# A change to a kernel

A Trainium2 kernel in raw Bass. Each change is traced through the code before it is run; then its result is given, and at the end why.

## The inputs

From the reference program:

~~~python
kernel_name = 'mk_early_fusion_d1_tok_img768_r4_62c36d'
~~~

The reference program's inputs, by name, type and shape:

~~~text
x: float32 [4, 32, 128, 128]
txt: float32 [4, 128, 192]
L0_tok_conv_w: float32 [128, 32, 8, 8]
L0_tok_conv_b: float32 [128]
L0_tok_ln1_g: float32 [2, 128]
L0_tok_ln1_b: float32 [2, 128]
L0_tok_qkv_w: float32 [2, 128, 1536]
L0_tok_out_w: float32 [2, 512, 128]
L0_tok_out_b: float32 [2, 128]
L0_tok_ln2_g: float32 [2, 128]
L0_tok_ln2_b: float32 [2, 128]
L0_tok_ff1_w: float32 [2, 128, 512]
L0_tok_ff1_b: float32 [2, 512]
L0_tok_ff2_w: float32 [2, 512, 128]
L0_tok_ff2_b: float32 [2, 128]
L0_tok_lnf_g: float32 [128]
L0_tok_lnf_b: float32 [128]
L0_tok_head_w: float32 [128, 192]
L0_tok_head_b: float32 [192]
L0_attn_g: float32 [512, 512]
L0_attn_attention_mask: float32 [1, 512]
L0_attn_Wq: float32 [192, 192]
L0_attn_bq: float32 [192]
L0_attn_Wv: float32 [192, 192]
L0_attn_bv: float32 [192]
L0_ffn_norm_scale: float32 [192]
L0_ffn_gate_w: float32 [16, 192]
L0_ffn_gate_b: float32 [16]
L0_ffn_mlp1_w: float32 [16, 768, 192]
L0_ffn_mlp1_b: float32 [16, 768]
L0_ffn_mlp2_w: float32 [16, 192, 384]
L0_ffn_mlp2_b: float32 [16, 192]
~~~

## The kernel

This version passes the check below. Parts that the changes do not touch are left out, as marked.

~~~python
import concourse.bass as bass
from concourse import mybir
from contextlib import ExitStack
import math
P = 128
NB, NPIX, D, KT = 4, 256, 128, 16
NT_IMG = NB * NPIX // P
LAYERS, INNER, HD, MLP = 2, 512, 64, 512
NPAIR = INNER // P
C, NH, DH = 192, 12, 16
NT = 12
KEYB = 12
QS = 1536
CB = C - P
QG = 4
QW = QS // QG
STK = 52
STKW = 64
ROW2 = 64
E, TOPK, FF = 16, 4, 384
BUCKET = QS + P
BIAS_BANK = (3, 4, 5, 0, 1, 2)
SPARE = E * BUCKET
MT = (TOPK * QS - E) // P + E
NSPARE = MT - TOPK * NT
COMB = C + CB
TOKEN = COMB + E
RW = TOKEN + 1
NW = 4
W1C = 2 * FF + FF
HROW = P // 2
DUMP = NT * P
LANE = [("conv", 0)]
# ... lines 34 to 36 left out
FIRST_LANE = LANE + [("S0", 0), ("S1", 0), ("S2", 0)]
TEXT_LANE = [("N", 0), ("PT", 0), ("PP", 0)]
CLOSE = [("PT", 0, 0), ("PP", 0, None), ("D2", 1, 3), ("H", 0, 1), ("T", LAYERS, 2), ("PP", 0, 0), ("T", LAYERS, 3),
         ("PT", 0, 1), ("H", 0, 2), ("H", 0, 3), ("S0", 0, 0), ("PP", 0, 1), ("PT", 0, 2), ("PT", 0, 3),
         ("S1", 0, 0), ("S2", 0, 0), ("PP", 0, 2), ("PP", 0, 3)]
def schedule():
    lanes = [(len(LANE) - 5 + i, TEXT_LANE, None, (6 * i + 2, 6 * i + 5)) for i in range(2)]
    lanes += [(b, LANE if b else FIRST_LANE, b, (3 * b, 3 * b + 1)) for b in range(NB)]
    order = [(*lane[slot - start], b, tiles) for slot in range(len(LANE) + NB - 1)
             for start, lane, b, tiles in lanes if 0 <= slot - start < len(lane)]
    order[1:3] = [order[2], order[1]]
    names = [job[:3] for job in order]
    begin = names.index(("PP", 0, None), names.index(("PP", 0, None)) + 1)
    named = dict(zip(names[begin:], order[begin:]))
    order[begin:] = [named[name] for name in CLOSE]
    return order
NORMS = ("conv", "C", "D2", "H", "N")
ACC_JOBS = {"conv": 2, "A": 2, "K": 1, "C": 2, "D2": 2, "H": 2}
ACT_JOBS = {"T": 1, "A": 2, "D1": 2, "PT": 1, "PP": 2}
TOK_ACC, TOK_ACT = [sum(_jobs.get(_s, 0) for _s, *_ in schedule()) for _jobs in (ACC_JOBS, ACT_JOBS)]
def fusion_kernel(nc, patches, conv_w, cols, rows, qkv_w, out_w, ff1_w, ff2_w, head_w, txt,
                  wqv_a, wqv_b, gate_a, gate_b, nscale, w1_a, w1_b, w2, b2, out, xs):
    f32, f16, i32, u32 = mybir.dt.float32, mybir.dt.float16, mybir.dt.int32, mybir.dt.uint32
    ALU, ACT, AX = mybir.AluOpType, mybir.ActivationFunctionType, mybir.AxisListType
    ctx = ExitStack()
    with ctx:
        def sb(name, shape, dt=f32):
            return ctx.enter_context(nc.sbuf_tensor(name, shape, dt))
        def sem(name):
            return ctx.enter_context(nc.semaphore(name))
        ps = ctx.enter_context(nc.psum_tensor("ps", [P, 8 * 512], f32))
        def bank(i):
            return ps[:, i * 512:(i + 1) * 512]
        big = sb("big", [P, E * 2 * 768 + E * 3 * C])
        at = [0]
        def carve(n):
            at[0] += n
            return big[:, at[0] - n:at[0]]
# ... lines 75 to 96 left out
        xt = [carve(RW) for _ in range(NW)]
# ... lines 98 to 124 left out
        over = mid[:, 128:128 + E * NT].rearrange("p (e t) -> p e t", e=E)
# ... lines 126 to 130 left out
        w_all = mid[:, 6720:6720 + MT]
# ... lines 132 to 134 left out
        glu = [mid[:, 896 + i * FF:1280 + i * FF] for i in range(2)]
        lin = [mid[:, 1664 + i * FF:2048 + i * FF] for i in range(2)]
        sig = [mid[:, 2432 + i * FF:2816 + i * FF] for i in range(2)]
        prod = [mid[:, 3200 + i * FF:3584 + i * FF] for i in range(2)]
        actv = [mid[:, 3968 + i * FF:4352 + i * FF] for i in range(2)]
        yt = [mid[:, 5504 + i * C:5696 + i * C] for i in range(NW)]
        v_dram = nc.dram_tensor("v_dram", (QS, C), f32, kind="Internal").ap()
        w1_cat = nc.dram_tensor("w1_cat", (E * P, W1C), f32, kind="Internal").ap()
        odd_sum = nc.dram_tensor("odd_sum", (DUMP + P, C), f32, kind="Internal").ap()
# ... lines 144 to 206 left out
        consts_ready = sem("consts_ready")
# ... lines 208 to 239 left out
        h_done, glu_ready, lin_ready, sig_ready = sem("h_done"), sem("glu_ready"), sem("lin_ready"), sem("sig_ready")
        prod_ready, actv_ready = sem("prod_ready"), sem("actv_ready")
        y_psum, y_sb = sem("y_psum"), sem("y_sb")
        y_ready2, y_out = sem("y_ready2"), [sem("y_out0"), sem("y_out1")]
        zero_sums, sums_joined = sem("zero_sums"), sem("sums_joined")
# ... lines 245 to 248 left out
        NCONST = 17
        def head_base(n):
            return 4 * n - 6 if not isinstance(n, int) or n >= 2 else 1
        def held_wait(eng, s, value):
            if not isinstance(value, int):
                value = eng.snap(value)
                eng.wait_ge(consts_ready, NCONST)
            eng.wait_ge(s, value)
        class Chain:
            def __init__(self, eng, s):
                self.eng, self.sem, self.base, self.n = eng, s, 0, 0
            def __call__(self, ins, held=False):
                self.n += 1
                ins.then_inc(self.sem, 1)
                (held_wait if held else type(self.eng).wait_ge)(self.eng, self.sem, self.base + self.n)
            def rebase(self, base):
                self.base, self.n = base, 0
        DVE_STEPS = 23
        POOL_STEPS = 2
        block = ctx.enter_context(nc.Block())
        @block.sync
        def _(sp):
# ... lines 271 to 298 left out
            def stacks(n, par):
                sp.wait_ge(stack_ready, n + 1)
                if n >= 2:
                    sp.wait_ge(scores_ready, (n - 1) * KEYB)
                sp.dma_start_transpose(out=keysT[par].rearrange("c (h n) -> c h n", n=P), in_=key_flat).then_inc(stack_in, 16)
                sp.dma_start_transpose(out=qrysT[par][:, 0:8 * P].rearrange("c (j n) -> c j n", n=P),
                                       in_=qry_flat).then_inc(stack_in, 16)
# ... lines 306 to 344 left out
            def load_weights(j, q):
                if not isinstance(j, int) or j >= NW:
                    sp.wait_ge(h_done, j * 2 - (2 * NW - 2))
                row = sp.value_load(exrow_i[0:1, bass.ds(j, 1)], min_val=0, max_val=(E - 1) * P)
                sp.dma_start(w1_tile[q], w1_cat[bass.ds(row, P), :]).then_inc(w1_in[q], 16)
            def load_rows(j, q):
                if not isinstance(j, int) or j >= NW:
                    sp.wait_ge(x_read, j - (NW - 1))
                    sp.wait_ge(x_copied, j - (NW - 1))
                row = sp.value_load(row_i[0:1, bass.ds(j, 1)], min_val=0, max_val=SPARE + (NSPARE - 1) * P)
                sp.dma_start(xt[q], xs[bass.ds(row, P), :]).then_inc(x_in[q], 16)
            load_weights(0, 0)
            for k in range(2):
                sp.wait_ge(rows_out[k], 16 * (TOPK * NT // 2 + 1))
            for j in range(NW):
                load_rows(j, j)
                if j + 1 < NW:
                    load_weights(j + 1, j + 1)
            with sp.Fori(1, MT // NW) as i:
                for q in range(NW):
                    load_rows(i * NW + q, q)
                    load_weights(i * NW + q, q)
            for j in range(MT // NW * NW, MT):
                load_rows(j, j % NW)
                load_weights(j, j % NW)
        @block.gpsimd
        def _(pool):
            step = Chain(pool, pool_step)
            nc.gpsimd.memset(ident[:], 0.0).then_inc(consts_ready, 1)
            nc.gpsimd.memset(ones[:], 1.0).then_inc(consts_ready, 1)
            nc.gpsimd.memset(ones16[:], 1.0).then_inc(consts_ready, 1)
            pool.wait_ge(consts_ready, 3)
            nc.gpsimd.affine_select(out=ident[:], in_=ident[:], compare_op=ALU.not_equal, fill=1.0, base=0,
                                    pattern=[[-1, P]], channel_multiplier=1).then_inc(consts_ready, 1)
            nc.gpsimd.affine_select(out=tri[:], in_=ones16[:], compare_op=ALU.is_gt, fill=0.0, base=0,
                                    pattern=[[1, P]], channel_multiplier=-1).then_inc(consts_ready, 1)
            nc.gpsimd.memset(zero_rows[:], 0.0).then_inc(consts_ready, 1)
            nc.gpsimd.memset(phalf[:], 0.5).then_inc(consts_ready, 1)
            nc.gpsimd.memset(nhalf[:], -0.5).then_inc(consts_ready, 1)
            nc.gpsimd.memset(mid[:, 2048:4096], 0.0).then_inc(consts_ready, 1)
            nc.gpsimd.memset(seen[:], 0.0).then_inc(consts_ready, 1)
            nc.gpsimd.memset(euler[:], math.e).then_inc(consts_ready, 1)
            for dst, pat, per_partition in ((iota_e, [[1, E]], 0), (bucket0, [[BUCKET, E]], 0), (token_no, [[P, NT]], 1)):
                nc.gpsimd.iota(dst[:], pattern=pat, base=0, channel_multiplier=per_partition,
                               allow_small_or_imprecise_dtypes=True).then_inc(consts_ready, 1)
            for i, dst in enumerate((*hnT[0], tT)):
                pool.wait_ge(consts_ready, NCONST - 3 + i)
                nc.gpsimd.memset(dst[CB:CB + 1, P:2 * P], 1.0).then_inc(consts_ready, 1)
            pool.wait_ge(consts_ready, NCONST)
            step(nc.gpsimd.iota(zero_rows[:, TOKEN:RW].bitcast(u32), pattern=[[0, 1]], base=DUMP, channel_multiplier=1))
            for k in range(2):
# ... lines 396 to 399 left out
            def ln_rstd(i, n):
                pool.wait_ge(mv_ready, i + 1)
                v, m, r = vps[i % 2], mv[i % 2], rstd[i % 2]
                step(nc.gpsimd.tensor_scalar(v[:, 0:n], m[:, 0:n, 1], 1e-5, None, ALU.add))
                nc.gpsimd.tensor_tensor(r[:, 0:n], v[:, 0:n], nhalf[:, 0:n], ALU.pow).then_inc(rstd_ready, 1)
            def norm_root(n):
                pool.wait_ge(ss_ready, n + 1)
                nc.gpsimd.tensor_tensor(nrm[:], ss[:], phalf[:, 0:NH], ALU.pow).then_inc(nrm_ready, 1)
            norms, qs, jobs = 0, 0, 0
            for stage, l, b, tiles in schedule():
# ... lines 410 to 412 left out
                if stage == "PT" and tiles[0] == 2:
                    pool.wait_ge(acc_taken, ctx_jobs)
                    nc.gpsimd.memset(key_both[:, :, :, 50:52], -0.5).then_inc(consts_ready, 1)
                    nc.gpsimd.memset(key_both[:, :, :, STK:STKW], 0.0).then_inc(consts_ready, 1)
                    nc.gpsimd.memset(qry_tok[:, :, STK:STKW], 0.0).then_inc(consts_ready, 1)
                    nc.gpsimd.memset(qry_more[:, :, STK:P], 0.0).then_inc(consts_ready, 1)
                    nc.gpsimd.memset(qry_tok[:, :, 48:50], -0.5).then_inc(consts_ready, 1)
                    for i, t in enumerate(hnT[1]):
                        pool.wait_ge(consts_ready, NCONST + 5 + i)
                        nc.gpsimd.memset(t[CB:CB + 1, P:2 * P], 1.0).then_inc(consts_ready, 1)
                    pool.wait_ge(consts_ready, NCONST + 7)
                if stage == "S0":
                    norm_root(0)
# ... lines 426 to 434 left out
                if stage == "Q":
                    for t in (2 * b, 2 * b + 1):
# ... lines 437 to 439 left out
                        nc.gpsimd.tensor_tensor(v, v, qrec[:, t, :].unsqueeze(2).broadcast_to([P, 8, HD]),
                                                ALU.mult).then_inc(qnorm_ready, 1)
                if stage in NORMS:
                    ln_rstd(norms, 2)
# ... lines 444 to 450 left out
            def head_v(n, r):
                nc.gpsimd.tensor_copy(vhead[r][:, :, 0:DH], v_perm[:, :, bass.ds(n * DH, DH)]).then_inc(vhead_ready, 1)
            def route(r):
                pool.wait_ge(onrm_ready, r + 1)
                hr = h_res[:, bass.ds(r, 1), :].rearrange("p a c -> p (a c)")
                nc.gpsimd.tensor_tensor(hr, hr, o_nrm[:], ALU.add).then_inc(h_ready, 1)
            def route2(r):
                held_wait(pool, lmv_ready, r + 1)
                step(nc.gpsimd.tensor_scalar(vps[0][:, 0:1], mv[0][:, 0, 1:2], 1e-5, None, ALU.add))
                nc.gpsimd.tensor_tensor(rstd[0][:, 0:1], vps[0][:, 0:1], nhalf[:, 0:1], ALU.pow).then_inc(lrstd_ready, 1)
                held_wait(pool, ms_ready, r + 1)
                step(nc.gpsimd.tensor_scalar(mse[:], ms[:], 1.0 / C, 1e-5, ALU.mult, ALU.add))
                nc.gpsimd.tensor_tensor(rms[:], mse[:], nhalf[:, 0:1], ALU.pow).then_inc(rms_ready, 1)
            def base_add(r):
                hr = h_res[:, bass.ds(r, 1), :].rearrange("p a c -> p (a c)")
                nc.gpsimd.tensor_tensor(hr, hr, ln[:], ALU.add).then_inc(base_ready, 1)
            def weights(r):
                held_wait(pool, gd_ready, r + 1)
                nc.gpsimd.tensor_tensor(wexp[:], euler[:], gd[:], ALU.pow).then_inc(wexp_ready, 1)
            def scatter(r, par):
                held_wait(pool, slots_ready, r + 1)
                for k in range(TOPK):
                    nc.gpsimd.indirect_dma_start(
                        xs[:, :], bass.IndirectOffsetOnAxis(ap=slot_u[par][:, k:k + 1], axis=0),
                        t_row[par][:], None).then_inc(rows_out[par], 16)
            def pool_head(n, par, old=True, prep2=True):
                pool.wait_ge(oacc_ready, n)
                head_v(n + 1, 1 - par)
                if old:
                    weights(n - 2)
                if prep2:
                    norm_root(n + 2)
                route(n - 1)
                route2(n - 1)
                base_add(n - 1)
                if old:
                    scatter(n - 2, par)
# ... lines 488 to 493 left out
            before = step.n
            with pool.Fori(0, 4) as i:
                for p in (0, 1):
                    step.rebase(i * (2 * POOL_STEPS) + (before + POOL_STEPS * p))
                    pool_head(i * 2 + (2 + p), p)
                    assert step.n == POOL_STEPS, step.n
            step.rebase(before + 8 * POOL_STEPS)
            pool_head(NT - 2, 0, prep2=False)
            nc.gpsimd.iota(edges, pattern=[[P, NT]], base=0, channel_multiplier=0,
                           allow_small_or_imprecise_dtypes=True).then_inc(plan_consts, 1)
            route(NT - 2)
            weights(NT - 3)
            route2(NT - 2)
            base_add(NT - 2)
            scatter(NT - 3, 1)
            weights(NT - 2)
            route(NT - 1)
            route2(NT - 1)
            scatter(NT - 2, 0)
            weights(NT - 1)
            base_add(NT - 1)
            scatter(NT - 1, 1)
            def expert(j, r, before=None):
                if before is not None:
                    pool.wait_ge(y_out[r], before)
                pool.wait_ge(sig_ready, j + 1)
                pool.wait_ge(prod_ready, j + 1)
                if not isinstance(j, int) or j >= 2:
                    pool.wait_ge(y_psum, j - 1)
                nc.gpsimd.tensor_tensor(actv[r], prod[r], sig[r], ALU.mult).then_inc(actv_ready, 1)
            def add_rows(j, q, before):
                r = q % 2
                if before is not None:
                    pool.wait_ge(y_out[r], before)
                held_wait(pool, y_ready2, j + 1)
                nc.gpsimd.indirect_dma_start(
                    sums[r], bass.IndirectOffsetOnAxis(ap=tok_idx[q], axis=0), yt[q], None,
                    compute_op=ALU.add).then_inc(y_out[r], 16)
            expert(0, 0)
            expert(1, 1)
            expert(2, 0)
            pool.wait_ge(out_init, 16)
            add_rows(0, 0, None)
            expert(3, 1)
            pool.wait_ge(zero_sums, 16)
            add_rows(1, 1, None)
            expert(4, 0)
            add_rows(2, 2, 16)
            expert(5, 1)
            add_rows(3, 3, 16)
            with pool.Fori(1, MT // NW) as i:
                for q in range(NW):
                    expert(i * NW + (q + 2), q % 2, i * 32 + q // 2 * 16)
                    add_rows(i * NW + q, q, None)
            expert(MT - 1, 0)
            for j in range(MT // NW * NW, MT):
                add_rows(j, j % NW, j // 2 * 16)
            pool.wait_ge(y_out[0], 16 * (MT // 2 + 1))
            pool.wait_ge(y_out[1], 16 * (MT // 2))
            pool.dma_start(out[0:DUMP, :].rearrange("(a b) c -> a (b c)", b=6),
                           odd_sum[0:DUMP, :].rearrange("(a b) c -> a (b c)", b=6),
                           max_dma_last_dim=4608, accum_op=ALU.add).then_inc(sums_joined, 16)
            pool.wait_ge(sums_joined, 16)
        @block.tensor
        def _(pe):
            acc, acts, kts = [0], [0], [0]
            def acc_job():
                if acc[0] >= 2:
                    pe.wait_ge(acc_taken, acc[0] - 1)
                acc[0] += 1
                return bank((acc[0] - 1) % 2)
            def act_job():
                if acts[0] >= 2:
                    pe.wait_ge(act_taken, acts[0] - 1)
                acts[0] += 1
                return bank(2 + (acts[0] - 1) % 2)
            b7 = bank(7)
            pe.wait_ge(consts_ready, NCONST)
            trks, trqs, ctxws = 0, 0, 0
            norms, qs, pts = 0, 0, 0
            norm_of, t_job, kt_of, v_job, trk_of, trq_of, ctx_job, ctxw_of, hid_job, pt_of, half_of = ({} for _ in range(11))
            for stage, l, b, tiles in schedule():
                mine = (2 * b, 2 * b + 1) if b is not None else ()
                if stage == "conv" and b < 2:
                    tile = [acc_job()[:, 0:D] for s in range(2)]
# ... lines 579 to 712 left out
                if stage == "PP":
                    pe.wait_ge(small_in, 16 * 9)
                    pe.wait_ge(consts_ready, NCONST + 7)
                    pe.wait_ge(act_taken, pt_of[tiles])
                    for s in range(2):
# ... lines 718 to 723 left out
            SETS = [ps[:, 0:QS], ps[:, QS:2 * QS]]
            oacc = bank(6)
            def scores(n_par, kb, s):
                if s is not None:
                    pe.wait_ge(probs_ready, s)
                for c, row, q0 in ((0, 0, 0), (2, ROW2, 256), (1, 0, 512)):
                    last = nc.tensor.matmul(SETS[kb % 2][:, c * 512:(c + 1) * 512],
                                            keysT[n_par][row:row + STK, kb * P:(kb + 1) * P],
                                            qrysT[n_par][row:row + STK, q0:q0 + 512], start=True, stop=True,
                                            tile_position=(row, 0))
                last.then_inc(scores_ready, 1)
            def weighted(n, par, kb):
                if kb == 0:
                    pe.wait_ge(vhead_ready, n + 1)
                    pe.wait_ge(oacc_ready, n)
                pe.wait_ge(probs_ready, n * KEYB + (kb + 1))
                for g in range(QG):
                    last = nc.tensor.matmul(oacc[32 * g:32 * g + 32, 0:QW], vhead[par][:, kb, :],
                                            probs[kb % 4][:, g * QW:(g + 1) * QW], start=(kb == 0),
                                            stop=(kb == KEYB - 1), tile_position=(0, 32 * g))
                last.then_inc(probs_used, 1)
            def out_transpose(r, job):
                pe.wait_ge(tr_taken, job)
                pe.wait_ge(oacc_ready, r + 1)
                for c in range(3):
                    last = nc.tensor.transpose(b7[:, c * P:(c + 1) * P], o_acc[:, c * P:(c + 1) * P], ident[:])
                last.then_inc(tr_ready, 1)
            def t_transpose(r, par, job):
                pe.wait_ge(tr_taken, job)
                pe.wait_ge(t_ready, r + 1)
                nc.tensor.transpose(b7[:, 0:P], t_row[par][:, 0:P], ident[:])
                nc.tensor.transpose(b7[0:CB, P:2 * P], t_row[par][:, P:C], ident[:]).then_inc(tr_ready, 1)
            def logits(job):
                pe.wait_ge(tr_taken, job)
                nc.tensor.matmul(b7[:, 0:E], tT[:, 0:P], gatea_sb[:], start=True, stop=False)
                nc.tensor.matmul(b7[:, 0:E], tT[0:CB + 1, P:2 * P], gateb_sb[:], start=False, stop=True).then_inc(tr_ready, 1)
            def ranks(r, job):
                pe.wait_ge(tr_taken, job)
                pe.wait_ge(mask_ready, r + 1)
                nc.tensor.matmul(b7[:, 0:E], tri[:], mask[:], start=True, stop=False)
                nc.tensor.matmul(b7[:, 0:E], ones16[:], seen[:], start=False, stop=True).then_inc(tr_ready, 1)
            def counts(job):
                pe.wait_ge(tr_taken, job)
                pe.wait_ge(slots_ready, NT)
                nc.tensor.matmul(b7[:, 0:E], ones16[:], seen[:], start=True, stop=True).then_inc(tr_ready, 1)
# ... lines 769 to 771 left out
                def ahead(kb):
                    if kb < KEYB:
                        scores(par, kb, n * KEYB + (kb - 1))
                    elif not last:
                        scores(1 - par, kb - KEYB, n * KEYB + (kb - 1))
# ... lines 777 to 823 left out
            def weighted_bias(pair):
                for s in range(2):
                    t = 2 * pair + s
                    last = nc.tensor.matmul(bank(BIAS_BANK[pair])[:, s * C:s * C + C], combT[:, t * P:(t + 1) * P], b2_sb,
                                            start=True, stop=True)
                last.then_inc(bias_psum, 1)
# ... lines 830 to 854 left out
            def x_transpose(j, q, n_loaded):
                pe.wait_ge(x_in[q], n_loaded)
                o = bank(7 * (q % 2))
                nc.tensor.transpose(o[:, 0:P], xt[q][:, 0:P], ident[:])
                nc.tensor.transpose(o[:, P:2 * P], xt[q][:, P:2 * P], ident[:]).then_inc(x_read, 1)
            def mlp1(j, q, n_loaded, narrow_first=False):
                r = q % 2
# ... lines 862 to 866 left out
                def wide(begins, ends):
                    for half in range(2):
                        for c in range(3):
                            last = nc.tensor.matmul(banks[half][:, c * P:(c + 1) * P],
                                                    w1_t[q][:, half * FF + c * P:half * FF + (c + 1) * P], xtT[r][:, 0:P],
                                                    start=begins and c == 0, stop=ends and c == 2)
                        if ends:
                            last.then_inc(h_done, 1)
                def narrow(begins, ends):
                    for c in range(3):
                        for half in range(2):
                            rows_ = slice(HROW * half, HROW * half + CB)
                            last = nc.tensor.matmul(banks[half][:, c * P:(c + 1) * P], w1_h[q][rows_, c * P:(c + 1) * P],
                                                    xtT[r][rows_, P:2 * P], start=begins and c == 0, stop=ends and c == 2,
                                                    tile_position=(HROW * half, 0))
                            if ends and c == 2:
                                last.then_inc(h_done, 1)
# ... lines 884 to 889 left out
            def mlp2(j, r):
                ex = pe.value_load(ej_i[0:1, bass.ds(j, 1)], min_val=0, max_val=E - 1)
                pe.wait_ge(actv_ready, j + 1)
                if not isinstance(j, int) or j >= 2:
                    pe.wait_ge(y_sb, j - 1)
                for c in range(3):
                    last = nc.tensor.matmul(bank(5 + r)[:, 0:C], actv[r][:, c * P:(c + 1) * P],
                                            w2_sb[:, bass.ds((ex * 3 + c) * C, C)], start=(c == 0), stop=(c == 2))
                last.then_inc(y_psum, 1)
            def two_tiles(j, q, loaded):
                mlp1(j, q, loaded + 16)
                mlp1(j + 1, q + 1, loaded + 16, narrow_first=True)
                x_transpose(j + 2, (q + 2) % NW, loaded + 16 * ((q + 2) // NW + 1))
                if not isinstance(j, int) or j + 3 < MT:
                    x_transpose(j + 3, (q + 3) % NW, loaded + 16 * ((q + 3) // NW + 1))
# ... lines 905 to 921 left out
        def _(act):
            acts = [0]
            def act_job():
                acts[0] += 1
                act.wait_ge(act_ready, acts[0])
                return bank(2 + (acts[0] - 1) % 2)
            act.wait_ge(cols_in, 16)
            kts, trks, acc, pts, half = 0, 0, 0, 0, {}
            for stage, l, b, tiles in schedule():
                if stage == "T":
# ... lines 932 to 935 left out
                    nc.scalar.activation(yT[:, b * NPIX:(b + 1) * NPIX], src[:, 0:NPIX], ACT.Identity,
                                         bias=cols_sb[:, o:o + 1], scale=cols_sb[:, g:g + 1]).then_inc(act_taken, 1)
                if stage == "A":
                    for hp in range(2):
                        act.wait_ge(kmax_ready, kts + 1)
                        for s in range(2):
                            h = 2 * hp + s
# ... lines 943 to 946 left out
                    for t in (2 * b, 2 * b + 1):
                        src = act_job()
                        nc.scalar.activation(v_tok[t], src, ACT.Identity).then_inc(act_taken, 1)
                    for s in range(2):
                        act.wait_ge(acc_taken, acc + s + 1)
                        nc.scalar.activation(q_tok[2 * b + s], q_tok[2 * b + s], ACT.Exp).then_inc(qexp_ready, 1)
                if stage == "B":
                    for t in (2 * b, 2 * b + 1):
                        trks += 1
                        act.wait_ge(trk_ready, trks)
                        nc.scalar.activation(k_tok[:, t, :], bank(7), ACT.Identity).then_inc(trk_taken, 1)
                if stage == "D1":
                    for hp in range(2):
# ... lines 960 to 965 left out
                if stage == "PT":
# ... lines 967 to 969 left out
                    nc.scalar.activation(both[:, :, 0:P], src[:, :, 0:P], ACT.Identity)
                    nc.scalar.activation(both[0:CB, :, P:2 * P], src[0:CB, :, P:2 * P], ACT.Identity).then_inc(act_taken, 1)
                if stage == "PP":
                    for t in tiles:
                        src = act_job()
                        nc.scalar.activation(qv[:, t, :], src[:, 0:2 * C], ACT.Identity).then_inc(act_taken, 1)
                acc += ACC_JOBS.get(stage, 0)
            SETS = [ps[:, 0:QS], ps[:, QS:2 * QS]]
            def act_head(n):
                for kb in range(KEYB):
                    act.wait_ge(scores_ready, n * KEYB + (kb + 1))
                    if not isinstance(n, int) or n * KEYB + kb >= 4:
                        act.wait_ge(probs_used, n * KEYB + kb - 3)
                    nc.scalar.activation(probs[kb % 4], SETS[kb % 2], ACT.Exp, scale=0.5).then_inc(probs_ready, 1)
                    if kb == 1 and not (isinstance(n, int) and n == 0):
                        sums_copy(n)
            def sums_copy(n):
                act.wait_ge(probs_used, n * KEYB)
                nc.scalar.activation(o_acc[:], bank(6)[:, 0:QW], ACT.Identity).then_inc(oacc_ready, 1)
            act_head(0)
            with act.Fori(1, NT) as i:
                act_head(i)
            sums_copy(NT)
            for i, cols_ in enumerate((slice(0, (NT - 2) * P), slice((NT - 2) * P, NT * P))):
                act.wait_ge(combT_psum, i + 1)
                nc.scalar.activation(combT[:, cols_], ps[0:E, cols_], ACT.Identity).then_inc(combT_ready, 1)
            act.wait_ge(plan_ready, 1)
            def x_copy(j, q):
                ex = act.value_load(ej_i[0:1, bass.ds(j, 1)], min_val=0, max_val=E - 1)
                act.wait_ge(x_read, j + 1)
                o = bank(7 * (q % 2))
                nc.scalar.activation(xtT[q % 2], o[:, 0:2 * P], ACT.Identity).then_inc(xT_ready, 1)
                nc.scalar.activation(w_all[:, bass.ds(j, 1)], xt[q][:, bass.ds(ex + COMB, 1)], ACT.Identity)
                nc.scalar.activation(tok_all[:, bass.ds(j, 1)], xt[q][:, TOKEN:RW].bitcast(u32),
                                     ACT.Identity).then_inc(x_copied, 1)
            def sigmoid(j, r):
                act.wait_ge(glu_ready, j + 1)
                nc.scalar.activation(sig[r], glu[r], ACT.Sigmoid, scale=1.702).then_inc(sig_ready, 1)
            def y_tile(j, q, before=None):
                held_wait(act, x_copied, j + 1)
                if before is not None:
                    act.wait_ge(y_out[q % 2], before)
                act.wait_ge(y_psum, j + 1)
                nc.scalar.activation(yt[q], bank(5 + q % 2)[:, 0:C], ACT.Identity, scale=w_all[:, bass.ds(j, 1)]).then_inc(y_sb, 1)
                nc.scalar.activation(tok_idx[q], tok_all[:, bass.ds(j, 1)], ACT.Identity).then_inc(y_ready2, 1)
            def two_tiles(j, q):
                sigmoid(j, 0)
                x_copy(j + 2, (q + 2) % NW)
                if not isinstance(j, int) or j + 3 < MT:
                    x_copy(j + 3, (q + 3) % NW)
                sigmoid(j + 1, 1)
            x_copy(0, 0)
            x_copy(1, 1)
            two_tiles(0, 0)
            act.wait_ge(bias_added, NT // 2)
            act.dma_start(out[0:DUMP, :].rearrange("(t p) c -> p t c", p=P), h_res[:]).then_inc(out_init, 16)
            for j in (2, 4, 6):
                two_tiles(j, j % NW)
                for t in (j - 2, j - 1):
                    y_tile(t, t % NW, 16 * (t // 2 - 1) if t >= NW else None)
            with act.Fori(2, MT // NW) as i:
                for q in (0, 2):
                    two_tiles(i * NW + q, q)
                    for k in (2, 1):
                        y_tile(i * NW + (q - k), (q - k) % NW, i * 32 + (q * 8 - 32))
            two_tiles(MT - 3, 0)
            for t in (MT - 5, MT - 4):
                y_tile(t, t % NW, 16 * (t // 2 - 1))
            sigmoid(MT - 1, 0)
            for t in (MT - 3, MT - 2, MT - 1):
                y_tile(t, t % NW, 16 * (t // 2 - 1))
        @block.vector
        def _(dve):
            step = Chain(dve, dve_step)
            acc, lns = [0], [0]
            def acc_job():
                acc[0] += 1
                dve.wait_ge(acc_ready, acc[0])
                return bank((acc[0] - 1) % 2)
            def norm_stats2(srcs):
                st, m = stat[lns[0] % 2], mv[lns[0] % 2]
                for s, x in enumerate(srcs):
                    step(nc.vector.bn_stats(st[:, s, :], x))
                for s in range(2):
                    last = nc.vector.bn_aggr(m[:, s, :], st[:, s, :])
                last.then_inc(mv_ready, 1)
                lns[0] += 1
            def norm_apply(i, srcs, dsts):
                m, r = mv[i % 2], rstd[i % 2]
                dve.wait_ge(rstd_ready, i + 1)
                dve.wait_ge(mv_ready, i + 1)
                for s, (x, y) in enumerate(zip(srcs, dsts)):
                    last = nc.vector.tensor_scalar(y, x, m[:, s, 0:1], r[:, s:s + 1], ALU.subtract, ALU.mult)
                last.then_inc(y_ready, 1)
            def image_rows(x, b):
                return [x[:, 2 * b + s, :] for s in range(2)]
            def image_norm(b):
                norm_stats2(image_rows(x_res, b))
                norm_apply(lns[0] - 1, image_rows(x_res, b), image_rows(x_nrm, b))
            def head_norm(count, tiles):
                if count >= 2:
                    dve.wait_ge(act_ready, pt_jobs[count - 2])
                norm_apply(head_lns[count], [h_res[:, t, :] for t in tiles], h_nrm[count % 2])
            b7 = bank(7)
            b7h = bank(7).bitcast(f16)
            def heads(ap):
                return ap.rearrange("p (h d) -> p h d", h=NH)
            def per_head(ap):
                return ap.unsqueeze(2).broadcast_to([P, NH, DH])
            def pairs(ap):
                return ap.rearrange("p (j i) c -> p i j c", i=2)
            def halves(ap):
                return ap.rearrange("p (i j) c -> p i j c", i=2)
            def prep_squares(n):
                qh = qv[:, bass.ds(n, 1), 0:C].rearrange("p a c -> p (a c)")
                step(nc.vector.tensor_tensor(sq[:], qh, qh, ALU.mult))
                nc.vector.reduce_sum(ss[:], heads(sq[:]), AX.X).then_inc(ss_ready, 1)
# ... lines 1087 to 1110 left out
            for stage, l, b, tiles in schedule():
# ... lines 1112 to 1154 left out
                if stage == "W":
                    ctxws += 1
                    dve.wait_ge(ctxw_ready, ctxws)
                    nc.vector.tensor_tensor(ctx_w[:, b, :, :], bank(7).rearrange("p (h n) -> p h n", h=NPAIR),
                                            krec8[:, :, b:b + 1].broadcast_to([P, NPAIR, D]),
                                            ALU.mult).then_inc(ctxw_taken, 1)
                if stage in ("C", "D2"):
                    dve.wait_ge(xbias_ready, bias_of[b])
# ... lines 1163 to 1197 left out
                if stage == "S1":
                    dve.wait_ge(consts_ready, NCONST + 7)
                    prep(0)
                    prep_squares(1)
# ... lines 1202 to 1210 left out
            def output(r, job):
                dve.wait_ge(tr_ready, job + 1)
                src = b7[:, 0:QW].rearrange("p (c g d) -> p c g d", c=3, g=QG)
                step(nc.vector.reciprocal(o_rec[:].unsqueeze(3), src[:, :, :, 16:17]))
                dst = o_nrm[:].rearrange("p (g c d) -> p c g d", g=QG, c=3)
                nc.vector.tensor_tensor(dst, src[:, :, :, 0:DH], o_rec[:].unsqueeze(3).broadcast_to([P, 3, QG, DH]),
                                        ALU.mult).then_inc(onrm_ready, 1)
                nc.vector.tensor_copy(bank_mark[:], ones[:, 0:1]).then_inc(tr_taken, 1)
            def norm_stats(r, par):
                hr = h_res[:, bass.ds(r, 1), :].rearrange("p a c -> p (a c)")
                dve.wait_ge(h_ready, r + 1)
                step(nc.vector.bn_stats(stat[0][:, 0, :], hr))
                nc.vector.memset(bank_mark[:], 0.0)
                nc.vector.bn_aggr(mv[0][:, 0, :], stat[0][:, 0, :]).then_inc(lmv_ready, 1)
            def norm_square(r, par):
                hr = h_res[:, bass.ds(r, 1), :].rearrange("p a c -> p (a c)")
                dve.wait_ge(lrstd_ready, r + 1)
                dve.wait_ge(lmv_ready, r + 1)
                step(nc.vector.tensor_scalar(ln[:], hr, mv[0][:, 0, 0:1], rstd[0][:, 0:1], ALU.subtract, ALU.mult))
                step(nc.vector.tensor_tensor(sq[:], ln[:], ln[:], ALU.mult))
                nc.vector.reduce_sum(ms[:], sq[:], AX.X).then_inc(ms_ready, 1)
            def norm_rows(r, par, half):
                row = t_row[par]
                dve.wait_ge(rms_ready, r + 1)
                dve.wait_ge(rows_out[par], half * (16 * TOPK) + 16)
                nc.vector.scalar_tensor_tensor(row[:, 0:C], ln[:], rms[:], nscale_sb[:], ALU.mult,
                                               ALU.mult).then_inc(t_ready, 1)
                nc.vector.scalar_tensor_tensor(row[:, C:C + CB], ln[:, P:C], rms[:], nscale_sb[:, P:C], ALU.mult, ALU.mult)
                nc.vector.tensor_copy(row[:, TOKEN:RW].bitcast(u32), token_no[:, bass.ds(r, 1)])
            def tT_copy(job):
                dve.wait_ge(tr_ready, job + 1)
                nc.vector.tensor_copy(tT[:, 0:P], b7[:, 0:P])
                nc.vector.tensor_copy(tT[0:CB, P:2 * P], b7[0:CB, P:2 * P]).then_inc(tr_taken, 1)
            def choose(r, job):
                dve.wait_ge(tr_ready, job + 1)
                nc.vector.tensor_copy(logit[:], b7[:, 0:E]).then_inc(tr_taken, 1)
                held_wait(dve, tr_taken, job + 1)
                step(nc.vector.max(top8[:], logit[:]))
                nc.vector.tensor_scalar(gd[:], top8[:, 0:TOPK], top8[:, 0:1], None, ALU.subtract).then_inc(gd_ready, 1)
                step(nc.vector.max_index(top_i[:], top8[:], logit[:]))
                step(nc.vector.tensor_copy(top_f[:], top_i[:, 0:TOPK]))
                step(nc.vector.tensor_tensor(onehot[:], iota_e[:].unsqueeze(1).broadcast_to([P, TOPK, E]),
                                             top_f[:].unsqueeze(2).broadcast_to([P, TOPK, E]), ALU.is_equal))
                with nc.allow_low_precision(reason="a sum of zeros and ones"):
                    nc.vector.reduce_sum(mask[:], onehot[:].rearrange("p k e -> p e k"), AX.X).then_inc(mask_ready, 1)
            def place(r, par, job):
                dve.wait_ge(tr_ready, job + 1)
                nc.vector.tensor_tensor(slot_e[:], b7[:, 0:E], bucket0[:], ALU.add).then_inc(tr_taken, 1)
                dve.wait_ge(tr_taken, job + 1)
                step(nc.vector.tensor_tensor(slot_oh[:], onehot[:], slot_e[:].unsqueeze(1).broadcast_to([P, TOPK, E]), ALU.mult))
                step(nc.vector.tensor_tensor(seen[:], seen[:], mask[:], ALU.add))
                step(nc.vector.reduce_sum(slot_f[:], slot_oh[:], AX.X))
                nc.vector.tensor_copy(slot_u[par][:], slot_f[:]).then_inc(slots_ready, 1)
            def weigh(r, par):
                comb = comb_all[:, bass.ds(r, 1), :].rearrange("p a e -> p (a e)")
                dve.wait_ge(wexp_ready, r + 1)
                nc.vector.tensor_tensor(slot_oh[:], onehot[:], wexp[:].unsqueeze(2).broadcast_to([P, TOPK, E]), ALU.mult)
                step(nc.vector.reduce_sum(wsum[:], wexp[:], AX.X))
                nc.vector.reduce_sum(slot_e[:], slot_oh[:].rearrange("p k e -> p e k"), AX.X)
                step(nc.vector.reciprocal(wrec[:], wsum[:]))
                nc.vector.tensor_scalar(t_row[par][:, COMB:TOKEN], slot_e[:], wrec[:], None, ALU.mult)
                step(nc.vector.tensor_scalar(comb, slot_e[:], wrec[:], None, ALU.mult))
# ... lines 1273 to 1334 left out
            step(nc.vector.tensor_tensor(tmpj, token_no[:, 0:1], sj, ALU.subtract))
            step(nc.vector.tensor_scalar(rowj, ej, float(BUCKET), None, ALU.mult))
            nc.vector.tensor_scalar(plan_cols[:, 0:1], ej, float(E - 1), None, ALU.min)
            nc.vector.scalar_tensor_tensor(plan_cols[:, 1:2], tmpj, float(P), rowj, ALU.mult,
                                           ALU.add).then_inc(plan_cols_ready, 1)
            dve.wait_ge(tr_ready, base + 6)
            nc.vector.tensor_copy(ej_i, b7[0:1, 0:MT])
            nc.vector.tensor_copy(row_i, b7[0:1, P:P + MT])
            nc.vector.tensor_scalar(exrow_i, b7[0:1, 0:MT], float(P), None, ALU.mult).then_inc(tr_taken, 1)
            dve.wait_ge(tr_taken, base + 6)
            nc.vector.tensor_copy(bank_mark[:], ones[:, 0:1]).then_inc(plan_ready, 1)
            dve.wait_ge(base_ready, NT)
            for t in range(0, NT, 2):
                dve.wait_ge(bias_psum, t // 2 + 1)
                pair = h_res[:, t:t + 2, :].rearrange("p t c -> p (t c)")
                nc.vector.tensor_tensor(pair, pair, bank(BIAS_BANK[t // 2])[:, 0:2 * C], ALU.add).then_inc(bias_added, 1)
            def clip(j, r):
                ex = dve.value_load(ej_i[0:1, bass.ds(j, 1)], min_val=0, max_val=E - 1)
                dve.wait_ge(h_done, j * 2 + 1)
                if not isinstance(j, int) or j >= 2:
                    dve.wait_ge(actv_ready, j - 1)
                for c in range(3):
                    last = nc.vector.tensor_scalar(glu[r][:, c * P:(c + 1) * P], bank(1 + r)[:, c * P:(c + 1) * P],
                                                   b1_cols[:, bass.ds(ex * 6 + c, 1)], 7.0, ALU.add, ALU.min)
                last.then_inc(glu_ready, 1)
                dve.wait_ge(h_done, j * 2 + 2)
                for c in range(3):
                    last = nc.vector.tensor_scalar(lin[r][:, c * P:(c + 1) * P], bank(3 + r)[:, c * P:(c + 1) * P],
                                                   b1_cols[:, bass.ds(ex * 6 + (3 + c), 1)], 8.0, ALU.add, ALU.min)
                last.then_inc(lin_ready, 1)
                dve.wait_ge(lin_ready, j + 1)
                nc.vector.scalar_tensor_tensor(prod[r], lin[r], -6.0, glu[r], ALU.max, ALU.mult).then_inc(prod_ready, 1)
            for j in range(4):
                clip(j, j % 2)
            with dve.Fori(2, MT // 2) as i:
                for r in (0, 1):
                    clip(i * 2 + r, r)
            clip(MT - 1, 0)
def kernel(**inputs):
    import numpy as np
    import concourse.bacc as bacc
    from concourse import mybir
    from concourse.bass_utils import run_bass_kernel_spmd as run
    a = {k.replace("L0_", ""): np.asarray(v) for k, v in inputs.items()}
    cc = np.ascontiguousarray
    def fold(w, k):
        return cc(np.moveaxis(w.reshape((k, 128) + w.shape[1:]), 0, 1))
    x = a["x"].reshape(4, 32, 16, 8, 16, 8).transpose(0, 1, 3, 5, 2, 4)
    w1 = a["ffn_mlp1_w"].reshape(16, 384, 2, 192).transpose(3, 0, 2, 1).reshape(192, 16 * 768)
    b1 = a["ffn_mlp1_b"].reshape(16, 384, 2).transpose(0, 2, 1).reshape(1, 16 * 768)
# ... lines 1385 to 1411 left out
    args = [nc.dram_tensor(n, v.shape, mybir.dt.from_np(v.dtype), kind="ExternalInput").ap() for n, v in arrays.items()]
    f32 = mybir.dt.float32
    out = nc.dram_tensor("out", (DUMP + P, C), f32, kind="ExternalOutput").ap()
    xs = nc.dram_tensor("expert_in", (SPARE + NSPARE * P, RW), f32, kind="Internal").ap()
# ... lines 1416 to 1419 left out
~~~

## The check

Each version is built for the chip and then run in the instruction-level simulator with its race detector on. The run must end, and the outputs must be finite and agree with the reference within bounds. A version can fail by a data race, a semaphore race, a deadlock, NaN or inf, wrong values, a read of memory that it has not written, or a refusal by the build. The simulator fills memory that was never written with NaN and refuses most reads of bytes that still belong to an earlier tile.

## Change 1, to the kernel above

~~~diff
--- before.py
+++ after.py
@@ -367,6 +367,7 @@
             for j in range(MT // NW * NW, MT):
                 load_rows(j, j % NW)
                 load_weights(j, j % NW)
+            sp.wait_ge(sums_joined, 16)
         @block.gpsimd
         def _(pool):
             step = Chain(pool, pool_step)
@@ -513,14 +514,6 @@
             weights(NT - 1)
             base_add(NT - 1)
             scatter(NT - 1, 1)
-            def expert(j, r, before=None):
-                if before is not None:
-                    pool.wait_ge(y_out[r], before)
-                pool.wait_ge(sig_ready, j + 1)
-                pool.wait_ge(prod_ready, j + 1)
-                if not isinstance(j, int) or j >= 2:
-                    pool.wait_ge(y_psum, j - 1)
-                nc.gpsimd.tensor_tensor(actv[r], prod[r], sig[r], ALU.mult).then_inc(actv_ready, 1)
             def add_rows(j, q, before):
                 r = q % 2
                 if before is not None:
@@ -529,23 +522,12 @@
                 nc.gpsimd.indirect_dma_start(
                     sums[r], bass.IndirectOffsetOnAxis(ap=tok_idx[q], axis=0), yt[q], None,
                     compute_op=ALU.add).then_inc(y_out[r], 16)
-            expert(0, 0)
-            expert(1, 1)
-            expert(2, 0)
             pool.wait_ge(out_init, 16)
             add_rows(0, 0, None)
-            expert(3, 1)
             pool.wait_ge(zero_sums, 16)
             add_rows(1, 1, None)
-            expert(4, 0)
-            add_rows(2, 2, 16)
-            expert(5, 1)
-            add_rows(3, 3, 16)
-            with pool.Fori(1, MT // NW) as i:
-                for q in range(NW):
-                    expert(i * NW + (q + 2), q % 2, i * 32 + q // 2 * 16)
-                    add_rows(i * NW + q, q, None)
-            expert(MT - 1, 0)
+            for j in range(2, MT // NW * NW):
+                add_rows(j, j % NW, j // 2 * 16)
             for j in range(MT // NW * NW, MT):
                 add_rows(j, j % NW, j // 2 * 16)
             pool.wait_ge(y_out[0], 16 * (MT // 2 + 1))
@@ -553,7 +535,6 @@
             pool.dma_start(out[0:DUMP, :].rearrange("(a b) c -> a (b c)", b=6),
                            odd_sum[0:DUMP, :].rearrange("(a b) c -> a (b c)", b=6),
                            max_dma_last_dim=4608, accum_op=ALU.add).then_inc(sums_joined, 16)
-            pool.wait_ge(sums_joined, 16)
         @block.tensor
         def _(pe):
             acc, acts, kts = [0], [0], [0]
@@ -999,12 +980,15 @@
                 act.wait_ge(x_read, j + 1)
                 o = bank(7 * (q % 2))
                 nc.scalar.activation(xtT[q % 2], o[:, 0:2 * P], ACT.Identity).then_inc(xT_ready, 1)
-                nc.scalar.activation(w_all[:, bass.ds(j, 1)], xt[q][:, bass.ds(ex + COMB, 1)], ACT.Identity)
+                nc.scalar.activation(w_all[:, bass.ds(j, 1)], xt[q][:, bass.ds(ex + COMB, 1)], ACT.Identity,
+                                     scale=1.0 / 1.702)
                 nc.scalar.activation(tok_all[:, bass.ds(j, 1)], xt[q][:, TOKEN:RW].bitcast(u32),
                                      ACT.Identity).then_inc(x_copied, 1)
-            def sigmoid(j, r):
+            def swish(j, r):
                 act.wait_ge(glu_ready, j + 1)
-                nc.scalar.activation(sig[r], glu[r], ACT.Sigmoid, scale=1.702).then_inc(sig_ready, 1)
+                if not isinstance(j, int) or j >= 2:
+                    act.wait_ge(actv_ready, j - 1)
+                nc.scalar.activation(sig[r], glu[r], ACT.Silu, scale=1.702).then_inc(sig_ready, 1)
             def y_tile(j, q, before=None):
                 held_wait(act, x_copied, j + 1)
                 if before is not None:
@@ -1013,11 +997,11 @@
                 nc.scalar.activation(yt[q], bank(5 + q % 2)[:, 0:C], ACT.Identity, scale=w_all[:, bass.ds(j, 1)]).then_inc(y_sb, 1)
                 nc.scalar.activation(tok_idx[q], tok_all[:, bass.ds(j, 1)], ACT.Identity).then_inc(y_ready2, 1)
             def two_tiles(j, q):
-                sigmoid(j, 0)
+                swish(j, 0)
                 x_copy(j + 2, (q + 2) % NW)
                 if not isinstance(j, int) or j + 3 < MT:
                     x_copy(j + 3, (q + 3) % NW)
-                sigmoid(j + 1, 1)
+                swish(j + 1, 1)
             x_copy(0, 0)
             x_copy(1, 1)
             two_tiles(0, 0)
@@ -1035,7 +1019,7 @@
             two_tiles(MT - 3, 0)
             for t in (MT - 5, MT - 4):
                 y_tile(t, t % NW, 16 * (t // 2 - 1))
-            sigmoid(MT - 1, 0)
+            swish(MT - 1, 0)
             for t in (MT - 3, MT - 2, MT - 1):
                 y_tile(t, t % NW, 16 * (t // 2 - 1))
         @block.vector
@@ -1352,7 +1336,7 @@
                 ex = dve.value_load(ej_i[0:1, bass.ds(j, 1)], min_val=0, max_val=E - 1)
                 dve.wait_ge(h_done, j * 2 + 1)
                 if not isinstance(j, int) or j >= 2:
-                    dve.wait_ge(actv_ready, j - 1)
+                    dve.wait_ge(sig_ready, j - 1)
                 for c in range(3):
                     last = nc.vector.tensor_scalar(glu[r][:, c * P:(c + 1) * P], bank(1 + r)[:, c * P:(c + 1) * P],
                                                    b1_cols[:, bass.ds(ex * 6 + c, 1)], 7.0, ALU.add, ALU.min)
@@ -1363,7 +1347,10 @@
                                                    b1_cols[:, bass.ds(ex * 6 + (3 + c), 1)], 8.0, ALU.add, ALU.min)
                 last.then_inc(lin_ready, 1)
                 dve.wait_ge(lin_ready, j + 1)
-                nc.vector.scalar_tensor_tensor(prod[r], lin[r], -6.0, glu[r], ALU.max, ALU.mult).then_inc(prod_ready, 1)
+                dve.wait_ge(sig_ready, j + 1)
+                if not isinstance(j, int) or j >= 2:
+                    dve.wait_ge(y_psum, j - 1)
+                nc.vector.scalar_tensor_tensor(actv[r], lin[r], -6.0, sig[r], ALU.max, ALU.mult).then_inc(actv_ready, 1)
             for j in range(4):
                 clip(j, j % 2)
             with dve.Fori(2, MT // 2) as i:
~~~

### Trace

1. The diff, hunk by hunk.
 - `sync`: appends `sp.wait_ge(sums_joined, 16)` after the last loads.
 - `gpsimd`: `expert` and its calls go. The `Fori` over `add_rows` becomes a Python loop over j = 2..59. The final wait on `sums_joined` goes.
 - `scalar`: `w_all` is scaled by 1/1.702. `sigmoid` becomes `swish`, with `ACT.Silu` and a new wait `actv_ready >= j - 1`.
 - `vector`: the wait before `glu` moves from `actv_ready` to `sig_ready`. The write of `prod` becomes a write of `actv[r]` from `lin[r]` and `sig[r]`, behind waits on `sig_ready` and `y_psum`, and it increments `actv_ready`.

2. Constants. MT = (4·1536 − 16)//128 + 16 = 47 + 16 = 63. MT//NW = 15, so the static Pool loop covers 2..59 and the tail covers 60..62. Vector covers 0..3, then `Fori(2, 31)` covers 4..61, then 62. ScalarE covers 0..7, `Fori(2, 15)` covers 8..59, then 60, 61 and 62. No tile is missed or repeated.

3. Does the final DMA still finish before the kernel ends? The Pool issues the accumulate with `.then_inc(sums_joined, 16)` and SP waits for the full 16 as its last act. Only that DMA increments the semaphore. The Trainium skill's DMA page says the full 16 means all data landed, and another engine's wait counts the same way.

4. Pool waits removed with `expert`: `y_out[r]`, `sig_ready`, `prod_ready`, `y_psum`. The `y_out` wait in the old loop was `i * 32 + q // 2 * 16`. For j = 4i + q, `j // 2 * 16` is equal to that: j = 5 gives 32, j = 59 gives 464. `add_rows(j)` now carries it itself. Adds of one parity still run one after another, each naming the count of every earlier add of that parity. The final waits are 16·32 for parity 0 (tiles 0, 2, .., 62: 32 tiles) and 16·31 for parity 1. Both agree.

5. Arithmetic. Before: `prod` = max(lin, −6)·glu, and `actv` = prod·sigmoid(1.702·glu). Now `sig` = Silu(1.702·glu) = 1.702·glu·sigmoid(1.702·glu), and `actv` = max(lin, −6)·sig, which is 1.702 times the old value. The second matmul is linear, and `y_tile` scales by `w_all[:, bass.ds(j, 1)]`, now weight/1.702. Does the scale also touch a bias of the second layer? That enters through `combT` and `b2_sb`, fed from `comb_all`, not from `w_all`. The factor cancels. Rows of padding keep weight zero.

6. Operands. `scalar_tensor_tensor(actv[r], lin[r], -6.0, sig[r], ALU.max, ALU.mult)` has two SBUF tensors of 384 columns on all partitions and one immediate, the form used before with `glu`. The start partition of every operand is 0, so no mixed quadrants. `Silu` is among the activation functions of the Trainium skill's ScalarE page. A constant scale is legal.

7. Buffer `sig`. Write: `swish(j)`. Read: Vector's `actv(j)` after `sig_ready >= j + 1`. Can `swish(2)` overwrite `sig[0]` while `actv(0)` reads it? It waits for `actv_ready >= 1`. For j = 30 the wait is 29, so `actv` 0..28 are done, tile 28 being the last user of slot 0. For 62 it is 61. Ordered.

8. Buffer `glu`. Vector's `glu(j)` waits for `sig_ready >= j - 1`, so `swish(j − 2)` has finished reading. Vector itself no longer reads `glu`. Ordered at j = 2 (value 1) and j = 62 (value 61).

9. Buffer `lin`. The old `actv_ready` wait also covered Vector's own earlier read. Is the write of `lin[r]` for j free of the read in `actv(j − 2)`? In `clip(j − 1)` Vector waits for `lin_ready >= j`, met by an instruction queued after `actv(j − 2)`. The ScalarE/VectorE/GpSimdE queues are strict FIFO by the Trainium skill's PSUM page, so that completion covers the earlier read. The read-after-write inside one clip still has `dve.wait_ge(lin_ready, j + 1)`.

10. Buffer `actv`. PE reads it in `mlp2` after `actv_ready >= j + 1`, now raised by Vector's writer itself. Overwrite at j waits for `y_psum >= j - 1`, so `mlp2(j − 2)` is complete; its increment sits on the last matmul. The `actv` bytes (`mid[:, 3968:4736]`) had other uses: may Vector write sooner than the Pool did? Vector passed `base_ready >= NT`. `h_done` for tile 0 needs `x_in`, which SP loads only after both `rows_out` counts, so the Pool's last scatters are behind it. ScalarE's earlier work precedes `x_copy(0)`, which feeds `mlp1(0)`. Nothing earlier is open.

11. Cycles. Vector now halts in each clip for ScalarE and for `mlp2(j − 2)`. First trips: `glu(0)`, `lin(0)`, `swish(0)`, `actv(0)`, then `glu(1)`. ScalarE reaches `swish(1)` after `x_copy(2)` and `x_copy(3)`, which need only x transposes on PE. `two_tiles` puts those after `mlp1(0)` and `mlp1(1)`. `actv(1)` follows.
 Tiles 2, 3: `actv(2)` needs `mlp2(0)`, which needs `actv(0)` and has no `y_sb` wait. `swish(3)` needs `actv(1)` and `glu(3)`, the latter behind `actv(2)`. `y_tile(0)` comes after `swish(3)`; nothing up to `actv(3)` needs `y_sb`, because `mlp2(1)` has none.
 Middle, j = 30: `actv(30)` needs `swish(30)` and `mlp2(28)`; `mlp2(28)` needs `actv(28)` and `y_tile(26)`, which ScalarE issues in its round of 28. `y_tile(26)` needs `y_out` for the add of tile 22, older still. Last: `actv(62)` needs `mlp2(60)`, which needs `y_tile(58)`, issued before `swish(62)`. No cycle among the printed waits.
 The placing of `mlp2` in the PE stream and the bank waits of `mlp1` are in left-out lines. In the printed lines only `expert` waited on `prod_ready`, which is now never raised.

12. Semaphore sources. `actv_ready` has Vector as its only producer, `sig_ready` ScalarE, `y_psum` PE, all only rising. `actv_ready` and `y_psum` each have waits on two engines, `sig_ready` on Vector alone, all without clears. New register-valued waits use j − 1 and j + 1, as neighbouring waits do.

13. PSUM. Vector still reads banks 1 to 4 and ScalarE banks 0, 5, 6 and 7. No bank gains an accessor. The loss of `prod` leaves no reader behind: the single printed reader was `expert`.

14. Weighing. The riskiest new access is Vector's write of `actv[r]` against the PE's read, closed by `dve.wait_ge(y_psum, j - 1)`; next is the reuse of `sig[r]`, closed by `act.wait_ge(actv_ready, j - 1)`. The remaining doubt is a PE order in the left-out lines that could tie `mlp2(j − 2)` to work behind `actv(j)`. Nothing printed does so, and the forecast is a pass.

Verdict before the run: it passes the check (chance of passing: 84 in 100).

### Result

The version passed the check. It also gave the right result on a Trainium2 chip.

## Why change 1 passed

A near version failed with a data race:

~~~text
RaceCondition: Single-core race (core 0)
READ(out) without proper synchronization with prior op WRITE(out) that updates y_out0 to 464, but this READ only waited on y_out0 >= 448. Both are SDMA packets (numbered per (queue, engine) ring, over the whole run, in the order their producers registered them): prior is packet #106 on SWDGE queue 0 (qPoolDynamic) engine 0; current is packet #108 on SWDGE queue 0 (qPoolDynamic) engine 0: same ring (engine 0), but no packet from #106 up to (not including) #108 carries DMB, and a bit on the later packet itself orders nothing before it. Remedy: DMB on the earlier packet (or one between them) if t [cut]
[cut]
~~~

From that version to this one:

~~~diff
--- before.py
+++ after.py
@@ -519,9 +519,5 @@
                 if before is not None:
                     pool.wait_ge(y_out[r], before)
-                if isinstance(j, int):
-                    pool.wait_ge(y_ready2, j + 1)
-                else:
-                    pool.wait_ge(consts_ready, NCONST)
-                    pool.wait_ge(y_ready2, j)
+                held_wait(pool, y_ready2, j + 1)
                 nc.gpsimd.indirect_dma_start(
                     sums[r], bass.IndirectOffsetOnAxis(ap=tok_idx[q], axis=0), yt[q], None,
@@ -531,10 +527,6 @@
             pool.wait_ge(zero_sums, 16)
             add_rows(1, 1, None)
-            add_rows(2, 2, 16)
-            add_rows(3, 3, 16)
-            with pool.Fori(1, MT // NW) as i:
-                counts = [pool.snap(i * NW + (q + 1)) for q in range(NW)]
-                for q in range(NW):
-                    add_rows(counts[q], q, None)
+            for j in range(2, MT // NW * NW):
+                add_rows(j, j % NW, j // 2 * 16)
             for j in range(MT // NW * NW, MT):
                 add_rows(j, j % NW, j // 2 * 16)
@@ -1024,5 +1016,5 @@
                     two_tiles(i * NW + q, q)
                     for k in (2, 1):
-                        y_tile(i * NW + (q - k), (q - k) % NW, i * 32 + (q * 8 - 16))
+                        y_tile(i * NW + (q - k), (q - k) % NW, i * 32 + (q * 8 - 32))
             two_tiles(MT - 3, 0)
             for t in (MT - 5, MT - 4):
~~~

The place most easily broken is the order of the accumulating DMAs. `add_rows` reads and rewrites rows of `sums[r]`, and removing `expert` removed its `pool.wait_ge(y_out[r], before)`, which in the old loop stood before each add. `add_rows(j, j % NW, j // 2 * 16)` puts it back: j // 2 is the number of earlier adds of that parity.

The near version passed `None` in its Pool loop. Order there came only indirectly, from ScalarE's wait before writing `yt`. In ScalarE's loop `i * 32 + (q * 8 - 16)` counted every earlier add. Tiles 58 and 59 lie in the Pool loop, but ScalarE handles them after its own loop, with `16 * (t // 2 - 1)`. For 58 that is 448, enough to reuse the slot that tile 54 had. The add of tile 56 is the 29th of its parity and raises `y_out0` to 464. The message prints exactly 464 and 448, and that the shared ring orders nothing; tile 58 is the likely reader, the message naming no tile. Here the Pool itself waits for 58 // 2 · 16 = 464, so ScalarE's waits need cover slot reuse only.

The rule is in the Trainium skill's DMA page: for an accumulate beside another access of the same bytes, wait for the earlier DMA's semaphore. The near version on a chip: not run.

The trace in hindsight. Step 4 decided it: it listed the `y_out[r]` wait lost with `expert`, matched j = 5 and j = 59 to 32 and 464, and saw that each add names every earlier add of its parity. Steps 7 to 11 closed the buffers and the cycle. Step 14 ranked the `actv` write as riskiest, though the near version broke at step 4's adds. Step 5 guessed that padding weights are zero and that `combT` comes from `comb_all`, both in left-out lines. Step 9 inferred completion from queue order. Step 11 left open where PE places `mlp2`; the pass settles that there is no deadlock in this version.

To carry over. When a block that is removed held the semaphore wait between accumulating DMAs to the same rows, recount the wait each remaining DMA has, the tiles handled outside the other engine's loop included: a count that frees a buffer slot can be one add short of ordering the accumulates.
